# A change to a kernel

A Trainium2 kernel in raw Bass. Each change is traced through the code before it is run; then its result is given, and at the end why.

## The inputs

The reference program's inputs, by name, type and shape:

~~~text
x: float32 [4, 32, 128]
ctx_1024: float32 [4, 512, 128]
L0_xattn_Wq_c: float32 [128, 128]
L0_xattn_bq_c: float32 [128]
L0_xattn_Wk_s: float32 [128, 128]
L0_xattn_bk_s: float32 [128]
L0_xattn_Wv_s: float32 [128, 128]
L0_xattn_bv_s: float32 [128]
L0_xattn_Wq_s: float32 [128, 128]
L0_xattn_bq_s: float32 [128]
L0_xattn_Wk_c: float32 [128, 128]
L0_xattn_bk_c: float32 [128]
L0_xattn_Wv_c: float32 [128, 128]
L0_xattn_bv_c: float32 [128]
L0_xattn_Wg: float32 [128, 256]
L0_xattn_bg: float32 [128]
L0_attn_wq1: float32 [16, 128, 8]
L0_attn_wk1: float32 [16, 128, 8]
L0_attn_wq2: float32 [16, 128, 8]
L0_attn_wk2: float32 [16, 128, 8]
L0_attn_wv: float32 [16, 128, 8]
L0_attn_ln_gamma: float32 [128]
L0_attn_ln_beta: float32 [128]
L0_attn_lamb: float32 []
L0_ffn_ln_w: float32 [128]
L0_ffn_Wg: float32 [128, 8]
L0_ffn_bg: float32 [8]
L0_ffn_W1a: float32 [8, 128, 512]
L0_ffn_b1a: float32 [8, 512]
L0_ffn_W1b: float32 [8, 128, 512]
L0_ffn_b1b: float32 [8, 512]
L0_ffn_W2: float32 [8, 512, 128]
L0_ffn_b2: float32 [8, 128]
L1_xattn_Wq: float32 [128, 128]
L1_xattn_bq: float32 [128]
L1_xattn_Wk: float32 [128, 128]
L1_xattn_bk: float32 [128]
L1_xattn_Wv: float32 [128, 128]
L1_xattn_bv: float32 [128]
L1_xattn_Wo: float32 [128, 128]
L1_xattn_bo: float32 [128]
L1_attn_W_query: float32 [128, 128]
L1_attn_W_key: float32 [128, 128]
L1_attn_W_value: float32 [128, 128]
L1_attn_W_proj: float32 [128, 128]
L1_attn_b_proj: float32 [128]
L1_ffn_up: float32 [8, 256, 128]
L1_ffn_gate: float32 [8, 256, 128]
L1_ffn_down: float32 [8, 128, 256]
L1_ffn_router: float32 [8, 128]
L1_ffn_w_up_s: float32 [256, 128]
L1_ffn_w_gate_s: float32 [256, 128]
L1_ffn_w_down_s: float32 [128, 256]
~~~

## The kernel

This version passes the check below. Parts that the changes do not touch are left out, as marked.

~~~python
from contextlib import ExitStack
import numpy as np
import concourse.bass as bass
from concourse import mybir
F32 = mybir.dt.float32
U32 = mybir.dt.uint32
ALU = mybir.AluOpType
ACT = mybir.ActivationFunctionType
AX = mybir.AxisListType.X
P = 128
B, L, D = 4, 32, 128
NCTX = 512
KC = NCTX // P
H, DH = 16, 8
NJ, HL = 4, 4
QW = D // NJ
E0N, F0 = 8, 512
FC0 = F0 // P
E1N, F1 = 8, 256
FC1 = F1 // P
R = NCTX // L
LO = R // 2 - 1
EPS = 1e-5
RMS_EPS = float(np.finfo(np.float32).eps)
SC0 = float(D) ** -0.5
SCH = float(DH) ** -0.5
(C_BQC, C_BKS, C_BVS, C_BQS, C_BKC, C_BVC, C_BG, C_LNW, C_BQ1, C_BK1, C_BV1) = range(11)
C_B1A = 11
C_B1B = C_B1A + E0N * FC0
N_COLS = C_B1B + E0N * FC0
R_GAMMA, R_BETA, R_BO, R_BPROJ, R_BG, R_LAMB = 0, D, 2 * D, 3 * D, 4 * D, 4 * D + E0N
N_ROWS = R_LAMB + 1
K_ID = 0
K_MF = K_ID + P
K_MQ = K_MF + HL
K_SEL = K_MQ + NJ
K_IOTA = K_SEL + L
K_ALIBI = K_IOTA + E0N
K_MH = K_ALIBI + NJ * L
N_CONST = K_MH + H
MASKED = -1e30
N = dict(start=9, y1=1, qc=2, qp=2, b_s2=2, s2=0, b_p0=1, p0=2, b_pc=0, pc=2, b_s2c=0, b_c2s=0, c2s=1, b_g=5, g=1, b_o0=4, o0=3, y2=1, b_v1=0, v1=0, b_s1=2, s1=0, b_e1=0, e1=2, a1=10, y3=1, b_x=10, b_y4=3, ux=1, ax=0, un=2, ox=5, y5=1, v3=1, s3=3, a3=1, o3=8, y6=1)
def shape_constants():
    k = np.zeros((P, N_CONST), np.float32)
    p = np.arange(P)
    k[:, K_ID:K_ID + P] = np.eye(P)
    k[:, K_MF:K_MF + HL] = (p[:, None] // DH) % HL == np.arange(HL)
    k[:, K_MQ:K_MQ + NJ] = p[:, None] // QW == np.arange(NJ)
    k[:, K_SEL:K_SEL + L] = p[:, None] % L == np.arange(L)
    k[:, K_IOTA:K_IOTA + E0N] = np.arange(E0N)
    k[:, K_MH:K_MH + H] = (p[:, None] // DH == np.arange(H)) * np.float32(SCH)
    slopes = np.float32(2.0) ** (np.float32(-8.0) * np.arange(1, H + 1, dtype=np.float32) / np.float32(H))
    for j in range(NJ):
        for hl in range(HL):
            t = np.arange(L, dtype=np.float32)
            bias = slopes[j * HL + hl] * (t[None, :] - t[:, None])
            bias[t[None, :] > t[:, None]] = MASKED
            k[hl * L:(hl + 1) * L, K_ALIBI + j * L:K_ALIBI + (j + 1) * L] = bias
    return k
def build(nc, A, out):
    with ExitStack() as ctx:
        def sb(name, shape, dt=F32):
            return ctx.enter_context(nc.sbuf_tensor(name, shape, dt))
        class Sems(dict):
            def __missing__(self, name):
                self[name] = ctx.enter_context(nc.semaphore(name))
                return self[name]
        s = Sems()
        x0 = sb("x0", [P, D])
        con = sb("con", [P, N_CONST])
        col = sb("col", [P, N_COLS])
        row = sb("row", [P, N_ROWS])
        w0 = sb("w0", [P, 8, D])
        w1 = sb("w1", [P, 5, D])
        w2 = sb("w2", [P, 8, D])
        wr = sb("wr", [P, 2, E0N])
        b2 = sb("b2", [E0N, D])
        ctxT = sb("ctxT", [P, B * NCTX])
        ctxN = sb("ctxN", [P, B * KC, D])
        wab = sb("wab", [P, E0N, 2, F0])
        wdn = sb("wdn", [P, E0N, FC0, D])
        wgu = sb("wgu", [P, E1N + 1, 2, F1])
        wdo = sb("wdo", [P, E1N + 1, FC1, D])
        ident = con[:, K_ID:K_ID + P]
        mask_f = con[:, K_MF:K_MF + HL]
        mask_q = con[:, K_MQ:K_MQ + NJ]
        sel = con[:, K_SEL:K_SEL + L]
        iota = con[:, K_IOTA:K_IOTA + E0N]
        alibi = con[:, K_ALIBI:K_ALIBI + NJ * L]
        mask_h = con[:, K_MH:K_MH + H]
        def cv(i):
            return col[:, i:i + 1]
        xeT = [t[:, k * NCTX:(k + 1) * NCTX] for t in (ctxN[:].rearrange("p c k -> p (c k)"), ctxT[:]) for k in range(NJ)]
        qbx = [wab[:, b // 2, b % 2].rearrange("p (h t) -> p h t", t=L) for b in range(B)]
        half = sb("half", [P, 1])
        blank = sb("blank", [P, P])
        warm = sb("warm", [P, 1])
        st6 = sb("st6", [P, 6, 6])
        mv = sb("mv", [P, 6, 2])
        ve = sb("ve", [P, 8])
# ... lines 101 to 104 left out
        qcT = sb("qcT", [P, P])
        kcT = sb("kcT", [P, P])
        vc = sb("vc", [P, D])
        qpT = sb("qpT", [P, P])
        qbk = sb("qbk", [P, 1])
        qsT = sb("qsT", [P, 2, P])
        m0 = sb("m0", [P, 4])
        e0 = sb("e0", [P, NCTX])
        p0T = sb("p0T", [P, KC, P])
        pcN = sb("pcN", [P, P])
        pcT = sb("pcT", [P, P])
        c2sT = sb("c2sT", [P, P])
        s2 = sb("s2", [P, 2, L])
        e2 = sb("e2", [P, 2, L])
        p2 = sb("p2", [P, 2, L])
# ... lines 120 to 136 left out
        rc = sb("rc", [P, 2, B * NJ])
        sm3 = sb("sm3", [P, B * NJ])
        mask2 = sb("mask2", [P, HL])
        rm = sb("rm", [P, 2, B, NJ, HL])
        um = sb("um", [P, 2, B, D])
        gl = sb("gl", [P, D])
        xb = sb("xb", [P, D])
        oml = sb("oml", [P, 1])
        tz = sb("tz", [P, D])
        qb3, kb3, ex3, eT3, rm3, um3 = qb[:, 0], kb[:, 0], ex[:, 0], eT[:, 0], rm[:, 0], um[:, 0]
        mx3, rc3 = mx[:, 0], rc[:, 0]
        aT3 = sb("aT3", [P, P])
        kx = sb("kx", [P, B, NCTX])
        vx = sb("vx", [P, B, KC, D])
        qxT = sb("qxT", [P, P])
        nmx = sb("nmx", [P, B * NJ])
        xe = sb("xe", [P, 3, NCTX])
        smx = sb("smx", [P, B * NJ])
        rx = sb("rx", [P, B, NJ])
        uxT = sb("uxT", [P, 2, P])
        rmx = sb("rmx", [P, B, NJ, HL])
        umx = sb("umx", [P, B, D])
        aTx = sb("aTx", [P, P])
        lg = sb("lg", [P, 2, E0N])
        top = sb("top", [P, 2, 8])
        idx = sb("idx", [P, 2, 8], U32)
        idf = sb("idf", [P, 2, 8])
        tw = sb("tw", [P, 6])
        oh = sb("oh", [P, 4, E0N])
        weT = sb("weT", [E0N, P])
        sa = sb("sa", [P, 4, P])
        hT = sb("hT", [P, 2, FC0, P])
        acc = sb("acc", [P, 2, D])
        sa1 = sb("sa1", [P, 3, FC1, P])
        hT1 = sb("hT1", [P, 3, FC1, P])
        acc1 = sb("acc1", [P, 2, D])
        PS = ctx.enter_context(nc.psum_tensor("PS", [P, 8, 512], F32))
        def bs(h):
            return slice(2 * h, 2 * h + 2)
        def gs(h):
            return slice(2 * h * NJ, (2 * h + 2) * NJ)
        T_BANK = (4, 5, 6, 4)
        U_BANK = (0, 1, 5, 7)
        def ab_banks(e, f):
            return (e % 2, 2 + e % 2) if e < E0N - 1 or f < FC0 // 2 else (6, 7)
        def ab_ready(e, f):
            return e + 1 if e < E0N - 1 or f < FC0 // 2 else e + 2
        def bg_bank(u):
            return 2 + u % 2 if u < B else u - B
        block = ctx.enter_context(nc.Block())
        @block.sync
        def _(sp):
            sp.dma_start(x0[:], A["x"]).then_inc(s["x_in"], 16)
            sp.dma_start(con[:], A["con"]).then_inc(s["con_in"], 16)
            sp.dma_start(w0[:, 0:2], A["w0"][:, 0:2]).then_inc(s["w0_in"], 16)
            sp.dma_start(col[:], A["col"]).then_inc(s["col_in"], 16)
            sp.dma_start(ctxT[:], A["ctxT"]).then_inc(s["ctxT_in"], 16)
            sp.dma_start(w0[:, 2:8], A["w0"][:, 2:8]).then_inc(s["w0_rest_in"], 16)
            sp.dma_start(w2[:], A["w2"]).then_inc(s["w2_in"], 16)
            sp.dma_start(ctxN[:], A["ctxN"]).then_inc(s["ctxN_in"], 16)
            sp.dma_start(w1[:], A["w1"]).then_inc(s["w1_in"], 16)
            sp.dma_start(row[:], A["row"].partition_broadcast(P)).then_inc(s["row_in"], 16)
            sp.dma_start(wr[:], A["wr"]).then_inc(s["wr_in"], 16)
            sp.dma_start(b2[:], A["b2"]).then_inc(s["b2_in"], 16)
            for e in range(0, E0N, 2):
                sp.dma_start(wab[:, e:e + 2], A["wab"][:, e:e + 2]).then_inc(s[f"wab{e}_in"], 16)
                sp.dma_start(wdn[:, e:e + 2], A["wdn"][:, e:e + 2]).then_inc(s[f"wdn{e}_in"], 16)
            sp.dma_start(wgu[:], A["wgu"]).then_inc(s["wgu_in"], 16)
            sp.dma_start(wdo[:], A["wdo"]).then_inc(s["wdo_in"], 16)
            sp.wait_ge(s["x"], 5)
            sp.dma_start(out, xs[6][:]).then_inc(s["out_done"], 16)
            sp.wait_ge(s["out_done"], 16)
        @block.gpsimd
        def _(g):
            g.memset(blank[:], 0.0).then_inc(s["blank"], 1)
            g.memset(half[:], -0.5).then_inc(s["half"], 1)
            for tile in (kb, vb):
                last = g.memset(tile[:], 0.0)
            last.then_inc(s["zeros"], 1)
            g.wait_ge(s["half"], 1)
            def rsqrt(k):
                g.wait_ge(s["var"], k + 1)
                g.tensor_tensor(rs[:, k:k + 1], ve[:, k:k + 1], half[:], ALU.pow).then_inc(s["rstd"], 1)
            rsqrt(0)
            rsqrt(1)
            rsqrt(2)
            rsqrt(3)
            rsqrt(4)
            g.wait_ge(s["qxT"], 1)
            for b in range(1, B):
                g.tensor_tensor(qbx[b], qxT[:, b * L:(b + 1) * L].unsqueeze(1).broadcast_to([P, H, L]),
                                mask_h.unsqueeze(2).broadcast_to([P, H, L]), ALU.mult).then_inc(s["qbx"], 1)
            rsqrt(5)
            rsqrt(6)
        @block.vector
        def _(v):
            steps = [0]
            def step():
                steps[0] += 1
                return steps[0]
            def layernorm(k, n):
                src = xs[n]
                v.bn_stats(st6[:, n, :], src[:]).then_inc(s["v_step"], 1)
                v.wait_ge(s["v_step"], step())
                v.bn_aggr(mv[:, n, :], st6[:, n, :]).then_inc(s["v_step"], 1)
                v.wait_ge(s["v_step"], step())
                v.tensor_scalar(ve[:, k:k + 1], mv[:, n, 1:2], EPS, None, ALU.add).then_inc(s["var"], 1)
                v.wait_ge(s["rstd"], k + 1)
                if n:
                    v.wait_ge(s["yN_turned"], n)
                v.tensor_scalar(yN[:], src[:], mv[:, n, 0:1], rs[:, k:k + 1], ALU.subtract, ALU.mult).then_inc(s["yN"], 1)
            v.wait_ge(s["x_in"], 16)
            layernorm(0, 0)
            v.wait_ge(s["yN_turned"], 1)
            v.tensor_copy(yT[:], PS[:, 7, 0:P]).then_inc(s["yT"], 1)
            v.wait_ge(s["col_in"], 16)
            v.wait_ge(s["qc_mm"], 1)
            v.tensor_scalar(qcT[:], PS[:, 7, 0:P], cv(C_BQC), SC0, ALU.add, ALU.mult).then_inc(s["qcT"], 1)
            v.wait_ge(s["qp_mm"], 1)
            v.tensor_copy(qpT[:], PS[:, 7, 0:P]).then_inc(s["qpT"], 1)
            v.tensor_copy(qbk[:], PS[:, 7, P:P + 1]).then_inc(s["qbk"], 1)
            v.tensor_scalar(hbg[:], cv(C_BG), 0.5, None, ALU.mult).then_inc(s["hbg"], 1)
            v.wait_ge(s["zeros"], 1)
            v.tensor_copy(vb[:, :, D:D + NJ], mask_q.unsqueeze(1).broadcast_to([P, B, NJ])).then_inc(s["vb_ones"], 1)
            v.wait_ge(s["s0_mm"], 1)
            v.tensor_reduce(m0[:, 0:1], PS[:, 0, :], AX, ALU.max, negate=True).then_inc(s["v_step"], 1)
            v.wait_ge(s["v_step"], step())
            v.wait_ge(s["qbk"], 1)
            v.scalar_tensor_tensor(m0[:, 1:2], m0[:, 0:1], qbk[:, 0:1], qbk[:], ALU.subtract, ALU.add).then_inc(s["m0b"], 1)
            v.wait_ge(s["s2_mm"], 1)
            sc2 = PS[:, 5, 256:256 + 2 * L].rearrange("p (r s) -> p r s", r=2)
            v.tensor_reduce(m2[:, 0:2], sc2, AX, ALU.max).then_inc(s["v_step"], 1)
            v.wait_ge(s["v_step"], step())
            v.tensor_tensor(s2[:], sc2, m2[:, 0:2].unsqueeze(2).broadcast_to([P, 2, L]), ALU.subtract).then_inc(s["s2"], 1)
            v.wait_ge(s["e0"], 1)
            v.reciprocal(m0[:, 3:4], m0[:, 2:3]).then_inc(s["r0"], 1)
            v.wait_ge(s["e2"], 1)
            v.tensor_reduce(m2[:, 2:4], e2[:], AX, ALU.add).then_inc(s["v_step"], 1)
            v.wait_ge(s["v_step"], step())
            v.reciprocal(m2[:, 4:6], m2[:, 2:4]).then_inc(s["v_step"], 1)
            v.wait_ge(s["v_step"], step())
            v.tensor_tensor(p2[:], e2[:], m2[:, 4:6].unsqueeze(2).broadcast_to([P, 2, L]), ALU.mult).then_inc(s["p2"], 1)
            v.wait_ge(s["p0_turned"], 1)
            v.tensor_copy(p0T[:, 0:2, :], PS[:, 4, 0:2 * P].rearrange("p (c k) -> p c k", c=2)).then_inc(s["p0T_a"], 1)
            v.wait_ge(s["p2"], 1)
            v.tensor_tensor(pa[:], p2[:, 0, :], p2[:, 1, :], ALU.add).then_inc(s["v_step"], 1)
            v.wait_ge(s["v_step"], step())
            v.transpose(paT[:], pa[:]).then_inc(s["v_step"], 1)
            v.wait_ge(s["v_step"], step())
            v.tensor_tensor(paBD[:].rearrange("p (b i) -> p b i", b=B), paT[:].unsqueeze(1).broadcast_to([P, B, L]),
                            mask_q.unsqueeze(2).broadcast_to([P, B, L]), ALU.mult).then_inc(s["paBD"], 1)
            v.wait_ge(s["pc_mm"], 1)
            v.wait_ge(s["r0"], 1)
            v.tensor_scalar(pcN[:], PS[:, 0, 0:P], m0[:, 3:4], None, ALU.mult).then_inc(s["pcN"], 1)
            v.wait_ge(s["pc_turned"], 1)
            v.tensor_copy(pcT[:], PS[:, 1, 0:P]).then_inc(s["pcT"], 1)
            v.wait_ge(s["s2c_mm"], 1)
            v.tensor_scalar(s2cT[:], PS[:, 5, 384:384 + P], 0.5, cv(C_BVC), ALU.mult, ALU.add).then_inc(s["s2cT"], 1)
            v.wait_ge(s["c2s_mm"], 1)
            v.tensor_scalar(c2sT[:], PS[:, 7, 0:P], cv(C_BVS), None, ALU.add).then_inc(s["c2sT"], 1)
            v.wait_ge(s["c2sT"], 1)
            v.wait_ge(s["s2cT"], 1)
            v.tensor_tensor(dif[:], c2sT[:], s2cT[:], ALU.subtract).then_inc(s["v_step"], 1)
            v.wait_ge(s["v_step"], step())
            v.scalar_tensor_tensor(base[:], dif[:], 0.5, s2cT[:], ALU.mult, ALU.add).then_inc(s["base"], 1)
            v.wait_ge(s["th"], 1)
            v.scalar_tensor_tensor(td[:], dif[:], 0.5, th[:], ALU.mult, ALU.mult).then_inc(s["v_step"], 1)
            v.wait_ge(s["v_step"], step())
            v.wait_ge(s["base"], 1)
            v.tensor_tensor(oT0[:], td[:], base[:], ALU.add).then_inc(s["oT0"], 1)
            v.wait_ge(s["o0_turned"], 1)
            v.tensor_tensor(xs[1][:], PS[:, 4, 0:P], x0[:], ALU.add).then_inc(s["x"], 1)
            v.wait_ge(s["x"], 1)
            layernorm(1, 1)
            v.wait_ge(s["yN_turned"], 2)
            v.tensor_copy(yT[:], PS[:, 7, 0:P]).then_inc(s["yT"], 1)
            def spread(dst, src):
                return v.tensor_tensor(dst, src.rearrange("p (b t) -> p b t", b=B).unsqueeze(2).broadcast_to([P, B, HL, L]),
                                       mask_f.unsqueeze(1).unsqueeze(3).broadcast_to([P, B, HL, L]), ALU.mult)
            def softmax_in(dst, peak, src):
                sc = src.rearrange("p (g s) -> p g s", s=L)
                v.tensor_reduce(peak, sc, AX, ALU.max).then_inc(s["v_step"], 1)
                v.wait_ge(s["v_step"], step())
                return v.tensor_tensor(dst.rearrange("p b (j s) -> p (b j) s", s=L), sc,
                                       peak.unsqueeze(2).broadcast_to([P, peak.shape[1], L]), ALU.subtract)
            def products(bank):
                return PS[:, bank, 0:2 * (D + NJ)].rearrange("p (b w) -> p b w", b=2)
            def normaliser(norm, inv, sums, mask):
                v.reciprocal(inv.rearrange("p (b j) -> p b j", b=2), sums).then_inc(s["v_step"], 1)
                v.wait_ge(s["v_step"], step())
                v.tensor_tensor(norm.rearrange("p b j h -> p (b j) h"), mask.unsqueeze(1).broadcast_to([P, 2 * NJ, HL]),
                                inv.unsqueeze(2).broadcast_to([P, 2 * NJ, HL]), ALU.mult).then_inc(s["v_step"], 1)
                return step()
            def blocks(dst, u, norm):
                return v.tensor_tensor(dst.rearrange("p b (g d) -> p b g d", d=DH), u[:, :, 0:D].rearrange("p b (g d) -> p b g d", d=DH),
                                       norm.rearrange("p b j h -> p b (j h)").unsqueeze(3).broadcast_to([P, 2, H, DH]),
                                       ALU.mult)
            v.wait_ge(s["q12_mm"], 1)
            spread(qb[:, 0], PS[:, 6, 0:P]).then_inc(s["qb"], 1)
            v.wait_ge(s["q12_mm"], 2)
            spread(qb[:, 1], PS[:, 7, 0:P]).then_inc(s["qb"], 1)
            v.wait_ge(s["row_in"], 16)
# ... lines 339 to 356 left out
            v.wait_ge(s["a1_mm"], 1)
            a1 = PS[:, 2, 0:D]
            v.bn_stats(st6[:, 5, :], a1).then_inc(s["v_step"], 1)
            v.wait_ge(s["v_step"], step())
            v.bn_aggr(mv[:, 5, :], st6[:, 5, :]).then_inc(s["v_step"], 1)
            v.wait_ge(s["v_step"], step())
            v.tensor_scalar(ve[:, 2:3], mv[:, 5, 1:2], EPS, None, ALU.add).then_inc(s["var"], 1)
            v.wait_ge(s["gl"], 1)
            v.scalar_tensor_tensor(tz[:], a1, mv[:, 5, 0:1], gl[:], ALU.subtract, ALU.mult).then_inc(s["v_step"], 1)
            v.wait_ge(s["v_step"], step())
            v.wait_ge(s["xb"], 1)
# ... lines 368 to 378 left out
            v.wait_ge(s["yN_turned"], 3)
            v.tensor_scalar(yT[:], PS[:, 7, 0:P], cv(C_LNW), None, ALU.mult).then_inc(s["yT"], 1)
            def route(n, bias):
                v.wait_ge(s["lg_mm"], n + 1)
                lgp = PS[:, 6, 0:E0N]
                if bias is None:
                    v.tensor_copy(lg[:, n], lgp).then_inc(s["lg"], 1)
                else:
                    v.tensor_tensor(lg[:, n], lgp, bias, ALU.add).then_inc(s["lg"], 1)
                v.wait_ge(s["lg"], n + 1)
                v.max(top[:, n], lg[:, n]).then_inc(s["v_step"], 1)
# ... lines 390 to 407 left out
            def gate0(e, f):
                n = e * FC0 + f
                v.wait_ge(s["ab_mm"], ab_ready(e, f))
                v.wait_ge(s["sa"], n + 1)
                if e >= 2 and f == 0:
                    v.wait_ge(s["y_mm"], e - 1)
                v.scalar_tensor_tensor(hT[:, e % 2, f], PS[:, ab_banks(e, f)[1], f * P:(f + 1) * P],
                                       cv(C_B1B + n), sa[:, n % 4], ALU.add, ALU.mult).then_inc(s["hT"], 1)
            def add0(e):
                v.wait_ge(s["y_mm"], e + 1)
                v.wait_ge(s["acc"], e + 1)
                v.scalar_tensor_tensor(acc[:, (e + 1) % 2] if e < E0N - 1 else xs[3][:],
                                       PS[:, 4 + e % 2, 0:D], oh[:, 2, e:e + 1], acc[:, e % 2],
                                       ALU.mult, ALU.add).then_inc(s["acc"], 1)
# ... lines 422 to 437 left out
            v.wait_ge(s["qx_mm"], 1)
            v.scalar_tensor_tensor(qbx[0], PS[:, 7, 0:L].unsqueeze(1).broadcast_to([P, H, L]), cv(C_BQ1),
                                   mask_h.unsqueeze(2).broadcast_to([P, H, L]), ALU.add, ALU.mult).then_inc(s["qbx0"], 1)
            v.tensor_scalar(qxT[:], PS[:, 7, 0:P], cv(C_BQ1), None, ALU.add).then_inc(s["qxT"], 1)
            def peak(n):
                v.wait_ge(s["sx_mm"], n + 1)
                v.tensor_reduce(nmx[:, n:n + 1], PS[:, n % NJ, :], AX, ALU.max, negate=True).then_inc(s["nmx"], 1)
            def turned(n):
                v.wait_ge(s["xe_turned"], n + 1)
                if n >= 2 * NJ:
                    v.wait_ge(s["ux_mm"], n // NJ - 1)
                w = slice(0, NCTX if n < B * NJ - 1 else NCTX // 2)
                v.tensor_copy(xeT[n % (2 * NJ)][:, w], PS[:, 5, w]).then_inc(s["xeT_odd"], 1)
            def own_a(b):
                v.wait_ge(s["ux_mm"], b + 1)
                v.tensor_copy(uxT[:, b % 2], PS[:, 6 + b % 2, 0:P]).then_inc(s["uxT"], 1)
                v.reciprocal(rx[:, b], smx[:, b * NJ:(b + 1) * NJ]).then_inc(s["v_step"], 1)
                v.wait_ge(s["v_step"], step())
                v.tensor_tensor(rmx[:, b], rx[:, b].unsqueeze(2).broadcast_to([P, NJ, HL]),
                                mask_q.unsqueeze(1).broadcast_to([P, NJ, HL]), ALU.mult).then_inc(s["rmx"], 1)
            def own_b(b):
                v.wait_ge(s["rmx"], b + 1)
                v.wait_ge(s["ux_turned"], b + 1)
                v.tensor_tensor(umx[:, b].rearrange("p (g d) -> p g d", d=DH),
                                PS[:, 6 + b % 2, P:2 * P].rearrange("p (g d) -> p g d", d=DH),
                                rmx[:, b].rearrange("p j h -> p (j h)").unsqueeze(2).broadcast_to([P, H, DH]),
                                ALU.mult).then_inc(s["umx"], 1)
            def own_c(b):
                v.wait_ge(s["ax_mm"], b + 1)
                v.tensor_scalar(aTx[:, b * L:(b + 1) * L], PS[:, 6 + b % 2, 2 * P:2 * P + L], cv(C_BV1), None, ALU.add).then_inc(s["aTx"], 1)
            v.tensor_tensor(tz[:], xs[3][:], row[:, R_BO:R_BO + D], ALU.add).then_inc(s["x3b"], 1)
            for n in range(B * NJ + 1):
# ... lines 470 to 500 left out
                v.wait_ge(s["v_step"], step())
                ready[h] = normaliser(rm3[:, bs(h)], rc3[:, gs(h)], sm3[:, gs(h)].rearrange("p (b j) -> p b j", b=2), mask_q)
            for h in range(2):
                v.wait_ge(s["u3_mm"], h + 1)
                v.wait_ge(s["v_step"], ready[h])
                blocks(um3[:, bs(h)], products(5 + h), rm3[:, bs(h)]).then_inc(s["um3"], 1)
            v.wait_ge(s["a3_mm"], 1)
            v.tensor_copy(aT3[:], PS[:, 4, 0:P]).then_inc(s["aT3"], 1)
            v.tensor_tensor(tz[:], xs[4][:], row[:, R_BPROJ:R_BPROJ + D], ALU.add).then_inc(s["v_step"], 1)
            v.wait_ge(s["v_step"], step())
            v.wait_ge(s["o3_mm"], 1)
            v.tensor_tensor(xs[5][:], PS[:, 7, 0:P], tz[:], ALU.add).then_inc(s["x"], 1)
            v.wait_ge(s["x"], 4)
            layernorm(6, 5)
            v.wait_ge(s["yN_turned"], 6)
            v.tensor_copy(yT[:], PS[:, 7, 0:P]).then_inc(s["yT"], 1)
            route(1, None)
            v.wait_ge(s["idf"], 2)
            v.tensor_scalar(oh[:, 3], iota, idf[:, 1, 0:1], None, ALU.is_equal).then_inc(s["oh3"], 1)
            for n in range(E1N + 2):
                if n <= E1N:
                    v.wait_ge(s["sa1"], n + 1)
                    if n >= 3:
                        v.wait_ge(s["y1_mm"], n - 2)
                    v.tensor_tensor(hT1[:, n % 3], PS[:, n % 4, 256:512].rearrange("p (f t) -> p f t", f=FC1),
                                    sa1[:, n % 3], ALU.mult).then_inc(s["hT1"], 1)
                if n >= 1:
                    k = n - 1
                    v.wait_ge(s["y1_mm"], k + 1)
                    src = PS[:, 4 + k % 2, 0:D]
                    if k == 0:
                        v.tensor_tensor(acc1[:, 0], src, xs[5][:], ALU.add).then_inc(s["acc1"], 1)
                    else:
                        v.wait_ge(s["acc1"], k)
                        v.wait_ge(s["oh3"], 1)
                        last = v.scalar_tensor_tensor(acc1[:, k % 2] if k < E1N else xs[6][:], src, oh[:, 3, k - 1:k],
                                                      acc1[:, (k - 1) % 2], ALU.mult, ALU.add)
                        last.then_inc(s["acc1"] if k < E1N else s["x"], 1)
        @block.scalar
        def _(a):
            def bg_out(u):
                a.wait_ge(s["bg_mm"], u + 1)
                src = PS[:, bg_bank(u), :]
                if u < B:
                    a.activation(kx[:, u], src, ACT.Identity, bias=cv(C_BK1)).then_inc(s["bg_out"], 1)
                else:
                    a.activation(vx[:, u - B].rearrange("p c k -> p (c k)"), src, ACT.Copy).then_inc(s["bg_out"], 1)
            values = vb[:, :, 0:D].rearrange("p b (j w) -> p b j w", j=NJ)
            def diagonal(dst, src):
                for q in range(NJ):
                    r = slice(q * QW, (q + 1) * QW)
                    last = a.activation(dst[r, :, q], src[r], ACT.Copy)
                return last
            a.wait_ge(s["half"], 1)
            a.activation(warm[:], half[:], ACT.Exp)
            a.wait_ge(s["col_in"], 16)
            a.wait_ge(s["kc_mm"], 1)
            a.activation(kcT[:], PS[:, 6, 0:P], ACT.Identity, bias=cv(C_BKC)).then_inc(s["kcT"], 1)
            a.wait_ge(s["qs_mm"], 1)
            a.activation(qsT[:].rearrange("p r t -> p (r t)"), PS[:, 4, 0:2 * P], ACT.Identity, bias=cv(C_BQS)).then_inc(s["qsT"], 1)
            a.wait_ge(s["m0b"], 1)
            a.activation(e0[:], PS[:, 0, :], ACT.Exp, bias=m0[:, 1:2], accum_out=m0[:, 2:3]).then_inc(s["e0"], 1)
            a.wait_ge(s["vc_mm"], 1)
            a.activation(vc[:], PS[:, 7, 0:P], ACT.Copy).then_inc(s["vc"], 1)
            a.wait_ge(s["s2"], 1)
            a.activation(e2[:], s2[:], ACT.Exp, scale=SC0).then_inc(s["e2"], 1)
            a.wait_ge(s["p0_turned"], 1)
            a.activation(p0T[:, 2:4, :], PS[:, 6, 0:2 * P].rearrange("p (c k) -> p c k", c=2), ACT.Copy).then_inc(s["p0T_b"], 1)
            a.wait_ge(s["g_mm"], 1)
            a.wait_ge(s["hbg"], 1)
            a.activation(th[:], PS[:, 6, 0:P], ACT.Tanh, bias=hbg[:, 0:1], scale=0.5).then_inc(s["th"], 1)
            for u in range(3):
                bg_out(u)
            a.wait_ge(s["zeros"], 1)
            for n in range(2):
                a.wait_ge(s["k12_mm"], n + 1)
                diagonal(kb[:, n], PS[:, 5 - n, 0:P].rearrange("p (b s) -> p b s", b=B)).then_inc(s["kb"], 1)
            a.wait_ge(s["v1_mm"], 1)
            diagonal(values, PS[:, 0, 0:P].rearrange("p (b w) -> p b w", b=B)).then_inc(s["vb"], 1)
            def exp1(k):
                n, h = divmod(k, 2)
                part = ex[:, n, bs(h)].rearrange("p b k -> p (b k)")
                a.wait_ge(s["ex1_sub"], k + 1)
                a.activation(part, part, ACT.Exp, scale=SCH).then_inc(s["ex1"], 1)
            def turned1(k):
                n, h = divmod(k, 2)
                a.wait_ge(s["e1_turned"], k + 1)
                a.activation(eT[:, n, bs(h)].rearrange("p b k -> p (b k)"), PS[:, T_BANK[k], 0:2 * P], ACT.Copy).then_inc(s["eT"], 1)
            exp1(0)
            for k in range(3):
                exp1(k + 1)
                turned1(k)
            turned1(3)
            bg_out(3)
            a.wait_ge(s["tw_d"], 1)
            a.activation(tw[:, 1:2], tw[:, 0:1], ACT.Exp).then_inc(s["tw_e"], 1)
            for e in range(E0N):
                for f in range(FC0):
                    n = e * FC0 + f
                    a.wait_ge(s["ab_mm"], ab_ready(e, f))
                    if n >= 4:
                        a.wait_ge(s["hT"], n - 3)
                    a.activation(sa[:, n % 4], PS[:, ab_banks(e, f)[0], f * P:(f + 1) * P], ACT.Silu, bias=cv(C_B1A + n)).then_inc(s["sa"], 1)
            def ex_tile(n):
                a.wait_ge(s["nmx"], n + 1)
                if n >= 3:
                    a.wait_ge(s["xe_turned"], n - 2)
                a.activation(xe[:, n % 3], PS[:, n % NJ, :], ACT.Exp, bias=nmx[:, n:n + 1],
                             accum_out=smx[:, n:n + 1]).then_inc(s["xe"], 1)
            def turned(n):
                a.wait_ge(s["xe_turned"], n + 1)
                if n >= 2 * NJ:
                    a.wait_ge(s["ux_mm"], n // NJ - 1)
                a.activation(xeT[n % (2 * NJ)], PS[:, 4, :], ACT.Copy).then_inc(s["xeT_even"], 1)
            for u in range(B, 2 * B):
                bg_out(u)
            for n in range(B * NJ + 1):
                if n < B * NJ:
                    ex_tile(n)
                if n % 2:
                    turned(n - 1)
            a.wait_ge(s["xe_turned"], B * NJ)
            half_tile = slice(NCTX // 2, NCTX)
            a.activation(xeT[2 * NJ - 1][:, half_tile], PS[:, 0, half_tile], ACT.Copy).then_inc(s["xeT_last"], 1)
            a.wait_ge(s["k3_mm"], 1)
            diagonal(kb3, PS[:, 5, 0:P].rearrange("p (b s) -> p b s", b=B)).then_inc(s["kb"], 1)
            a.wait_ge(s["v3_mm"], 1)
            diagonal(values, PS[:, 4, 0:P].rearrange("p (b w) -> p b w", b=B)).then_inc(s["vb3"], 1)
            for h in range(2):
                part = ex3[:, 2 * h:2 * h + 2].rearrange("p b k -> p (b k)")
                a.wait_ge(s["ex3_sub"], h + 1)
                a.activation(part, part, ACT.Exp, scale=SCH).then_inc(s["ex3"], 1)
            for h in range(2):
                a.wait_ge(s["e3_turned"], h + 1)
                a.activation(eT3[:, 2 * h:2 * h + 2].rearrange("p b k -> p (b k)"), PS[:, 2 + h, 0:2 * P], ACT.Copy).then_inc(s["eT3"], 1)
            for n in range(E1N + 1):
                a.wait_ge(s["gu_mm"], n + 1)
                if n >= 3:
                    a.wait_ge(s["hT1"], n - 2)
                a.activation(sa1[:, n % 3], PS[:, n % 4, 0:256].rearrange("p (f t) -> p f t", f=FC1), ACT.Silu).then_inc(s["sa1"], 1)
        @block.tensor
        def _(t):
            def mm(o, lhsT, rhs, start=True, stop=True):
                return t.matmul(o, lhsT, rhs, start=start, stop=stop, skip_group_check=True)
            def turn_y(n):
                t.wait_ge(s["yN"], n)
                t.transpose(PS[:, 7, 0:P], yN[:], ident).then_inc(s["yN_turned"], 1)
            def fill(bank, n):
                for _ in range(n):
                    mm(PS[:, bank, 0:P], blank[:], blank[:])
            piece = [0]
            def bg(n):
                for k in range(piece[0], piece[0] + n):
                    u, c = divmod(k, KC)
                    if k == 0:
                        t.wait_ge(s["w2_in"], 16)
                    if 2 <= u < B and c == 0:
                        t.wait_ge(s["bg_out"], u - 1)
                    part = ctxT[:, (u % B) * NCTX + c * P:(u % B) * NCTX + (c + 1) * P]
                    o = PS[:, bg_bank(u), c * P:(c + 1) * P]
                    last = mm(o, w2[:, 1], part) if u < B else mm(o, part, w2[:, 2])
                    if c == KC - 1:
                        last.then_inc(s["bg_mm"], 1)
                piece[0] += n
            t.wait_ge(s["blank"], 1)
            fill(1, N["start"])
            t.wait_ge(s["con_in"], 16)
            turn_y(1)
            fill(1, N["y1"])
            t.wait_ge(s["w0_in"], 16)
            t.wait_ge(s["yT"], 1)
            mm(PS[:, 7, 0:P], w0[:, 0], yT[:]).then_inc(s["qc_mm"], 1)
            fill(1, N["qc"])
            t.wait_ge(s["qcT"], 1)
            mm(PS[:, 7, 0:P], w0[:, 1], qcT[:])
            mm(PS[:, 7, P:P + 1], qcT[:], cv(C_BKS)).then_inc(s["qp_mm"], 1)
            fill(1, N["qp"])
            t.wait_ge(s["ctxT_in"], 16)
            t.wait_ge(s["qpT"], 1)
            for b in range(B):
                last = mm(PS[b * L:(b + 1) * L, 0, :], qpT[:, b * L:(b + 1) * L], ctxT[:, b * NCTX:(b + 1) * NCTX])
            last.then_inc(s["s0_mm"], 1)
            t.wait_ge(s["w0_rest_in"], 16)
            mm(PS[:, 6, 0:P], w0[:, 4], yT[:]).then_inc(s["kc_mm"], 1)
            near = ctxT[:].rearrange("c (b i r) -> c r b i", b=B, r=R)
            for r in range(2):
                last = mm(PS[:, 4, r * P:(r + 1) * P], w0[:, 3], near[:, LO + r])
            last.then_inc(s["qs_mm"], 1)
            t.wait_ge(s["qsT"], 1)
            t.wait_ge(s["kcT"], 1)
            for r in range(2):
                for b in range(B):
                    last = mm(PS[b * L:(b + 1) * L, 5, 256 + r * L:256 + (r + 1) * L],
                              qsT[:, r, b * L:(b + 1) * L], kcT[:, b * L:(b + 1) * L])
            last.then_inc(s["s2_mm"], 1)
            t.wait_ge(s["qbk"], 1)
            mm(PS[:, 7, 0:P], yT[:], w0[:, 5]).then_inc(s["vc_mm"], 1)
            bg(N["b_s2"])
            fill(1, N["s2"])
            t.wait_ge(s["e0"], 1)
            for c in range(KC):
                last = t.transpose(PS[:, 4 + 2 * (c // 2), (c % 2) * P:(c % 2 + 1) * P], e0[:, c * P:(c + 1) * P], ident)
            last.then_inc(s["p0_turned"], 1)
            bg(N["b_p0"])
            fill(1, N["p0"])
            t.wait_ge(s["p0T_a"], 1)
            t.wait_ge(s["p0T_b"], 1)
            t.wait_ge(s["ctxN_in"], 16)
            for c in range(KC):
                for b in range(B):
                    last = mm(PS[b * L:(b + 1) * L, 0, 0:D], p0T[:, c, b * L:(b + 1) * L], ctxN[:, b * KC + c],
                              start=(c == 0), stop=(c == KC - 1))
            last.then_inc(s["pc_mm"], 1)
            bg(N["b_pc"])
            fill(1, N["pc"])
            t.wait_ge(s["pcN"], 1)
            t.transpose(PS[:, 1, 0:P], pcN[:], ident).then_inc(s["pc_turned"], 1)
            t.wait_ge(s["paBD"], 1)
            t.wait_ge(s["vc"], 1)
            mm(PS[:, 5, 384:384 + P], vc[:], paBD[:]).then_inc(s["s2c_mm"], 1)
            bg(N["b_s2c"])
            t.wait_ge(s["pcT"], 1)
            mm(PS[:, 7, 0:P], w0[:, 2], pcT[:]).then_inc(s["c2s_mm"], 1)
            bg(N["b_c2s"])
            fill(1, N["c2s"])
            t.wait_ge(s["s2cT"], 1)
            t.wait_ge(s["c2sT"], 1)
            mm(PS[:, 6, 0:P], w0[:, 7], s2cT[:], stop=False)
            mm(PS[:, 6, 0:P], w0[:, 6], c2sT[:], start=False).then_inc(s["g_mm"], 1)
            bg(N["b_g"])
            fill(1, N["g"])
            t.wait_ge(s["oT0"], 1)
            t.transpose(PS[:, 4, 0:P], oT0[:], ident).then_inc(s["o0_turned"], 1)
            bg(N["b_o0"])
            fill(1, N["o0"])
            turn_y(2)
            fill(1, N["y2"])
            t.wait_ge(s["yT"], 2)
            t.wait_ge(s["w1_in"], 16)
            mm(PS[:, 6, 0:P], w1[:, 0], yT[:]).then_inc(s["q12_mm"], 1)
            mm(PS[:, 5, 0:P], w1[:, 1], yT[:]).then_inc(s["k12_mm"], 1)
            mm(PS[:, 7, 0:P], w1[:, 2], yT[:]).then_inc(s["q12_mm"], 1)
            mm(PS[:, 4, 0:P], w1[:, 3], yT[:]).then_inc(s["k12_mm"], 1)
            def values_mm(bank, w):
                for b in range(B):
                    for q in range(NJ):
                        last = mm(PS[q * L:(q + 1) * L, bank, b * QW:(b + 1) * QW], yT[:, b * L:(b + 1) * L], w[:, q * QW:(q + 1) * QW])
                return last
            values_mm(0, w1[:, 4]).then_inc(s["v1_mm"], 1)
            bg(N["b_v1"])
            fill(1, N["v1"])
            for n in range(2):
                t.wait_ge(s["qb"], n + 1)
                t.wait_ge(s["kb"], n + 1)
                for b in range(B):
                    last = mm(PS[:, 6 + n, b * P:(b + 1) * P], qb[:, n, b].rearrange("p h t -> p (h t)"),
                              kb[:, n, b].rearrange("p j s -> p (j s)"))
                last.then_inc(s["s1_mm"], 1)
            bg(N["b_s1"])
            fill(1, N["s1"])
            def turn1(k):
                n, h = divmod(k, 2)
                t.wait_ge(s["ex1"], k + 1)
                if k == 3:
                    t.wait_ge(s["eT"], 1)
                for b in range(2):
                    last = t.transpose(PS[:, T_BANK[k], b * P:(b + 1) * P], ex[:, n, 2 * h + b], ident)
                last.then_inc(s["e1_turned"], 1)
            def products(bank, eT_of, h):
                for b in range(2):
                    last = mm(PS[:, bank, b * (D + NJ):(b + 1) * (D + NJ)], eT_of[:, 2 * h + b], vb[:, 2 * h + b])
                return last
            def value1(k):
                t.wait_ge(s["eT"], k + 1)
                products(U_BANK[k], eT[:, k // 2], k % 2).then_inc(s["u1_mm"], 1)
            turn1(0)
            turn1(1)
            bg(N["b_e1"])
            fill(1, N["e1"])
            t.wait_ge(s["vb"], 1)
            t.wait_ge(s["vb_ones"], 1)
# ... lines 782 to 794 left out
            bg(B * KC - piece[0])
            fill(1, N["a1"])
            turn_y(3)
            fill(1, N["y3"])
            t.wait_ge(s["yT"], 3)
            t.wait_ge(s["wr_in"], 16)
# ... lines 801 to 814 left out
            def down0(e):
                if e % 2 == 0:
                    t.wait_ge(s[f"wdn{e}_in"], 16)
                if e >= 2:
                    t.wait_ge(s["acc"], e)
                for f in range(FC0):
                    t.wait_ge(s["hT"], FC0 * e + f + 1)
                    last = mm(PS[:, 4 + e % 2, 0:D], hT[:, e % 2, f], wdn[:, e, f], start=(f == 0), stop=(f == FC0 - 1))
                last.then_inc(s["y_mm"], 1)
            up0(0)
            for e in range(E0N):
# ... lines 826 to 831 left out
                if e == 0:
                    t.wait_ge(s["weT"], 1)
                    t.wait_ge(s["b2_in"], 16)
                    mm(PS[:, 6, 0:P], weT[:], b2[:]).then_inc(s["b2_mm"], 1)
            bg(N["b_x"])
            turn_y(4)
            bg(N["b_y4"])
            t.wait_ge(s["yT"], 4)
            mm(PS[:, 7, 0:P], w2[:, 0], yT[:]).then_inc(s["qx_mm"], 1)
# ... lines 841 to 843 left out
            def score(n):
                b, j = divmod(n, NJ)
                if b and j == 0:
                    t.wait_ge(s["qbx"], b)
                if n < NJ:
                    t.wait_ge(s["bg_out"], B + n + 1)
                else:
                    t.wait_ge(s["xe"], n - NJ + 1)
                mm(PS[:, j, :], qbx[b][:, j * HL:(j + 1) * HL].rearrange("p h t -> p (h t)"), kx[:, b]).then_inc(s["sx_mm"], 1)
            def copied(n):
                if n == B * NJ - 1:
                    t.wait_ge(s["xeT_last"], 1)
                t.wait_ge(s["xeT_odd"] if n % 2 else s["xeT_even"], n // 2 + 1)
            def turn(n):
                t.wait_ge(s["xe"], n + 1)
                if n >= 2:
                    copied(n - 2)
                for c in range(KC):
                    bank = 0 if n == B * NJ - 1 and c >= KC // 2 else 4 + n % 2
                    last = t.transpose(PS[:, bank, c * P:(c + 1) * P], xe[:, n % 3, c * P:(c + 1) * P], ident)
                last.then_inc(s["xe_turned"], 1)
            def values(b):
                if b >= 2:
                    t.wait_ge(s["aTx"], b - 1)
                for n in range(NJ * b, NJ * (b + 1)):
                    copied(n)
                for c in range(KC):
                    for j in range(NJ):
                        q = slice(j * QW, (j + 1) * QW)
                        last = mm(PS[q, 6 + b % 2, 0:P], vx[:, b, c, q], xeT[(NJ * b + j) % (2 * NJ)][:, c * P:(c + 1) * P],
                                  start=(c == 0), stop=(c == KC - 1))
                last.then_inc(s["ux_mm"], 1)
            def unturn(b):
                t.wait_ge(s["uxT"], b + 1)
                t.transpose(PS[:, 6 + b % 2, P:2 * P], uxT[:, b % 2], ident).then_inc(s["ux_turned"], 1)
            def fold(b):
                t.wait_ge(s["umx"], b + 1)
                mm(PS[:, 6 + b % 2, 2 * P:2 * P + L], umx[:, b], sel).then_inc(s["ax_mm"], 1)
# ... lines 882 to 895 left out
            unturn(B - 2)
            fill(3, N["ux"])
            fold(B - 2)
            values(B - 1)
            unturn(B - 1)
            fill(3, N["un"])
            fold(B - 1)
            fill(3, N["ax"])
            t.wait_ge(s["aTx"], B)
            mm(PS[:, 5, 0:P], aTx[:], w2[:, 3]).then_inc(s["ox_mm"], 1)
            for h in range(2):
                mm(PS[:, h, 0:2 * P].rearrange("p (b k) -> p b k", b=2), ident, alibi.unsqueeze(1).broadcast_to([P, 2, NJ * L]),
                   stop=False)
            fill(3, N["ox"])
            turn_y(5)
            fill(3, N["y5"])
            t.wait_ge(s["yT"], 5)
            mm(PS[:, 6, 0:P], w2[:, 4], yT[:]).then_inc(s["q3_mm"], 1)
            mm(PS[:, 5, 0:P], w2[:, 5], yT[:]).then_inc(s["k3_mm"], 1)
            values_mm(4, w2[:, 6]).then_inc(s["v3_mm"], 1)
            fill(3, N["v3"])
            t.wait_ge(s["qb3"], 1)
            t.wait_ge(s["kb"], 3)
            for b in range(B):
                last = mm(PS[:, b // 2, b % 2 * P:(b % 2 + 1) * P], qb3[:, b].rearrange("p h t -> p (h t)"),
                          kb3[:, b].rearrange("p j s -> p (j s)"), start=False)
                if b % 2:
                    last.then_inc(s["s3_mm"], 1)
            fill(3, N["s3"])
            for b in range(B):
                if b % 2 == 0:
# ... lines 927 to 938 left out
            last.then_inc(s["a3_mm"], 1)
            fill(3, N["a3"])
            t.wait_ge(s["aT3"], 1)
            mm(PS[:, 7, 0:P], aT3[:], w2[:, 7]).then_inc(s["o3_mm"], 1)
            fill(3, N["o3"])
            turn_y(6)
            fill(3, N["y6"])
            t.wait_ge(s["yT"], 6)
            mm(PS[:, 6, 0:E0N], yT[:], wr[:, 1]).then_inc(s["lg_mm"], 1)
            t.wait_ge(s["wgu_in"], 16)
            t.wait_ge(s["wdo_in"], 16)
            def up1(n):
                if n >= 4:
                    t.wait_ge(s["hT1"], n - 3)
                for k in range(2):
                    for f in range(FC1):
                        last = mm(PS[:, n % 4, (k * FC1 + f) * P:(k * FC1 + f + 1) * P], wgu[:, n, k, f * P:(f + 1) * P], yT[:])
                last.then_inc(s["gu_mm"], 1)
            def down1(n):
                if n >= 2:
                    t.wait_ge(s["acc1"], n - 1)
                t.wait_ge(s["hT1"], n + 1)
                for f in range(FC1):
                    last = mm(PS[:, 4 + n % 2, 0:D], hT1[:, n % 3, f], wdo[:, n, f], start=(f == 0), stop=(f == FC1 - 1))
                last.then_inc(s["y1_mm"], 1)
# ... lines 964 to 969 left out
def kernel(**inputs):
    import concourse.bacc as bacc
    from concourse.bass_utils import run_bass_kernel_spmd
    I = {k: np.asarray(a) for k, a in inputs.items()}
    ctx = I["ctx_1024"].reshape(B * NCTX, D)
    def stack(*ws):
        return np.stack(ws, 1)
    def heads(w):
        return w.transpose(1, 0, 2).reshape(D, D)
    def chunks(w):
        return w.reshape(w.shape[0], -1, P, w.shape[2]).transpose(2, 0, 1, 3)
# ... lines 981 to 987 left out
    arrays = {
# ... lines 989 to 991 left out
        "row": np.concatenate([I["L0_attn_ln_gamma"], I["L0_attn_ln_beta"], I[x1 + "bo"], I["L1_attn_b_proj"],
                               I["L0_ffn_bg"], I["L0_attn_lamb"].reshape(1)]),
        "w0": stack(I[x0 + "Wq_c"].T, I[x0 + "Wk_s"], I[x0 + "Wv_s"].T, I[x0 + "Wq_s"].T, I[x0 + "Wk_c"].T,
                    I[x0 + "Wv_c"].T, I[x0 + "Wg"][:, :D].T, I[x0 + "Wg"][:, D:].T),
        "w1": stack(*[heads(I["L0_attn_" + n]) for n in ("wq1", "wk1", "wq2", "wk2", "wv")]),
# ... lines 997 to 1000 left out
        "ctxT": ctx.T,
        "ctxN": ctx.reshape(B * KC, P, D).transpose(1, 0, 2),
        "wab": np.stack([I["L0_ffn_W1a"], I["L0_ffn_W1b"]]).transpose(2, 1, 0, 3),
        "wdn": chunks(I["L0_ffn_W2"]),
# ... lines 1005 to 1008 left out
    A = {}
    for name, a in arrays.items():
        arrays[name] = a = np.ascontiguousarray(a)
        A[name] = nc.dram_tensor(f"in_{name}", a.shape, mybir.dt.from_np(a.dtype), kind="ExternalInput").ap()
    out = nc.dram_tensor("out_x", (P, D), F32, kind="ExternalOutput").ap()
# ... lines 1014 to 1017 left out
~~~

## The check

Each version is built for the chip and then run in the instruction-level simulator with its race detector on. The run must end, and the outputs must be finite and agree with the reference within bounds. A version can fail by a data race, a semaphore race, a deadlock, NaN or inf, wrong values, a read of memory that it has not written, or a refusal by the build. The simulator fills memory that was never written with NaN and refuses most reads of bytes that still belong to an earlier tile.

## Change 1, to the kernel above

~~~diff
--- before.py
+++ after.py
@@ -39,7 +39,7 @@
 K_MH = K_ALIBI + NJ * L
 N_CONST = K_MH + H
 MASKED = -1e30
-N = dict(start=9, y1=1, qc=2, qp=2, b_s2=2, s2=0, b_p0=1, p0=2, b_pc=0, pc=2, b_s2c=0, b_c2s=0, c2s=1, b_g=5, g=1, b_o0=4, o0=3, y2=1, b_v1=0, v1=0, b_s1=2, s1=0, b_e1=0, e1=2, a1=10, y3=1, b_x=10, b_y4=3, ux=1, ax=0, un=2, ox=5, y5=1, v3=1, s3=3, a3=1, o3=8, y6=1)
+N = dict(start=9, y1=1, qc=2, qp=2, b_s2=0, s2=4, b_p0=0, p0=1, b_pc=0, pc=2, b_s2c=0, b_c2s=0, c2s=1, b_g=5, g=1, b_o0=4, o0=3, y2=1, b_v1=0, v1=0, b_s1=2, s1=0, b_e1=0, e1=2, a1=10, y3=1, b_x=10, b_y4=3, ux=1, ax=0, un=2, ox=5, y5=1, v3=1, s3=3, a3=1, o3=8, y6=1)
 def shape_constants():
     k = np.zeros((P, N_CONST), np.float32)
     p = np.arange(P)
@@ -192,8 +192,8 @@
             sp.dma_start(col[:], A["col"]).then_inc(s["col_in"], 16)
             sp.dma_start(ctxT[:], A["ctxT"]).then_inc(s["ctxT_in"], 16)
             sp.dma_start(w0[:, 2:8], A["w0"][:, 2:8]).then_inc(s["w0_rest_in"], 16)
+            sp.dma_start(ctxN[:], A["ctxN"]).then_inc(s["ctxN_in"], 16)
             sp.dma_start(w2[:], A["w2"]).then_inc(s["w2_in"], 16)
-            sp.dma_start(ctxN[:], A["ctxN"]).then_inc(s["ctxN_in"], 16)
             sp.dma_start(w1[:], A["w1"]).then_inc(s["w1_in"], 16)
             sp.dma_start(row[:], A["row"].partition_broadcast(P)).then_inc(s["row_in"], 16)
             sp.dma_start(wr[:], A["wr"]).then_inc(s["wr_in"], 16)
@@ -263,6 +263,8 @@
             v.wait_ge(s["v_step"], step())
             v.wait_ge(s["qbk"], 1)
             v.scalar_tensor_tensor(m0[:, 1:2], m0[:, 0:1], qbk[:, 0:1], qbk[:], ALU.subtract, ALU.add).then_inc(s["m0b"], 1)
+            v.wait_ge(s["p0_turned"], 1)
+            v.tensor_copy(p0T[:, 0:2, :], PS[:, 4, 0:2 * P].rearrange("p (c k) -> p c k", c=2)).then_inc(s["p0T_a"], 1)
             v.wait_ge(s["s2_mm"], 1)
             sc2 = PS[:, 5, 256:256 + 2 * L].rearrange("p (r s) -> p r s", r=2)
             v.tensor_reduce(m2[:, 0:2], sc2, AX, ALU.max).then_inc(s["v_step"], 1)
@@ -276,8 +278,6 @@
             v.reciprocal(m2[:, 4:6], m2[:, 2:4]).then_inc(s["v_step"], 1)
             v.wait_ge(s["v_step"], step())
             v.tensor_tensor(p2[:], e2[:], m2[:, 4:6].unsqueeze(2).broadcast_to([P, 2, L]), ALU.mult).then_inc(s["p2"], 1)
-            v.wait_ge(s["p0_turned"], 1)
-            v.tensor_copy(p0T[:, 0:2, :], PS[:, 4, 0:2 * P].rearrange("p (c k) -> p c k", c=2)).then_inc(s["p0T_a"], 1)
             v.wait_ge(s["p2"], 1)
             v.tensor_tensor(pa[:], p2[:, 0, :], p2[:, 1, :], ALU.add).then_inc(s["v_step"], 1)
             v.wait_ge(s["v_step"], step())
@@ -556,16 +556,16 @@
             a.wait_ge(s["col_in"], 16)
             a.wait_ge(s["kc_mm"], 1)
             a.activation(kcT[:], PS[:, 6, 0:P], ACT.Identity, bias=cv(C_BKC)).then_inc(s["kcT"], 1)
-            a.wait_ge(s["qs_mm"], 1)
-            a.activation(qsT[:].rearrange("p r t -> p (r t)"), PS[:, 4, 0:2 * P], ACT.Identity, bias=cv(C_BQS)).then_inc(s["qsT"], 1)
             a.wait_ge(s["m0b"], 1)
             a.activation(e0[:], PS[:, 0, :], ACT.Exp, bias=m0[:, 1:2], accum_out=m0[:, 2:3]).then_inc(s["e0"], 1)
+            a.wait_ge(s["qs_mm"], 1)
+            a.activation(qsT[:].rearrange("p r t -> p (r t)"), PS[:, 3, 0:2 * P], ACT.Identity, bias=cv(C_BQS)).then_inc(s["qsT"], 1)
+            a.wait_ge(s["p0_turned"], 1)
+            a.activation(p0T[:, 2:4, :], PS[:, 6, 0:2 * P].rearrange("p (c k) -> p c k", c=2), ACT.Copy).then_inc(s["p0T_b"], 1)
             a.wait_ge(s["vc_mm"], 1)
             a.activation(vc[:], PS[:, 7, 0:P], ACT.Copy).then_inc(s["vc"], 1)
             a.wait_ge(s["s2"], 1)
             a.activation(e2[:], s2[:], ACT.Exp, scale=SC0).then_inc(s["e2"], 1)
-            a.wait_ge(s["p0_turned"], 1)
-            a.activation(p0T[:, 2:4, :], PS[:, 6, 0:2 * P].rearrange("p (c k) -> p c k", c=2), ACT.Copy).then_inc(s["p0T_b"], 1)
             a.wait_ge(s["g_mm"], 1)
             a.wait_ge(s["hbg"], 1)
             a.activation(th[:], PS[:, 6, 0:P], ACT.Tanh, bias=hbg[:, 0:1], scale=0.5).then_inc(s["th"], 1)
@@ -684,15 +684,8 @@
             mm(PS[:, 6, 0:P], w0[:, 4], yT[:]).then_inc(s["kc_mm"], 1)
             near = ctxT[:].rearrange("c (b i r) -> c r b i", b=B, r=R)
             for r in range(2):
-                last = mm(PS[:, 4, r * P:(r + 1) * P], w0[:, 3], near[:, LO + r])
+                last = mm(PS[:, 3, r * P:(r + 1) * P], w0[:, 3], near[:, LO + r])
             last.then_inc(s["qs_mm"], 1)
-            t.wait_ge(s["qsT"], 1)
-            t.wait_ge(s["kcT"], 1)
-            for r in range(2):
-                for b in range(B):
-                    last = mm(PS[b * L:(b + 1) * L, 5, 256 + r * L:256 + (r + 1) * L],
-                              qsT[:, r, b * L:(b + 1) * L], kcT[:, b * L:(b + 1) * L])
-            last.then_inc(s["s2_mm"], 1)
             t.wait_ge(s["qbk"], 1)
             mm(PS[:, 7, 0:P], yT[:], w0[:, 5]).then_inc(s["vc_mm"], 1)
             bg(N["b_s2"])
@@ -701,6 +694,13 @@
             for c in range(KC):
                 last = t.transpose(PS[:, 4 + 2 * (c // 2), (c % 2) * P:(c % 2 + 1) * P], e0[:, c * P:(c + 1) * P], ident)
             last.then_inc(s["p0_turned"], 1)
+            t.wait_ge(s["qsT"], 1)
+            t.wait_ge(s["kcT"], 1)
+            for r in range(2):
+                for b in range(B):
+                    last = mm(PS[b * L:(b + 1) * L, 5, 256 + r * L:256 + (r + 1) * L],
+                              qsT[:, r, b * L:(b + 1) * L], kcT[:, b * L:(b + 1) * L])
+            last.then_inc(s["s2_mm"], 1)
             bg(N["b_p0"])
             fill(1, N["p0"])
             t.wait_ge(s["p0T_a"], 1)
~~~

### Trace

1. Hunks in order.
   - `N`: `b_s2` 2→0, `s2` 0→4, `b_p0` 1→0, `p0` 2→1. These are counts of `bg` pieces and `fill` matmuls, so they touch `bg_mm` and banks 1, 2 and 3.
   - sync: the `ctxN` load is issued before `w2`; each keeps its own semaphore.
   - vector: the `p0_turned` wait and the `p0T[:, 0:2]` copy from bank 4 move ahead of the `s2_mm` work.
   - scalar: `qsT` comes after `e0` and reads bank 3 instead of 4; the `p0T[:, 2:4]` copy (bank 6) comes before `vc`.
   - tensor: the qs matmuls write bank 3; the s2 matmuls (bank 5) with their `qsT`/`kcT` waits move after the e0 transposes.

2. DMA order. `ctxN_in` is awaited before `pc_mm`, and `w2_in` in `bg` at `k == 0`. Each semaphore has one DMA adding 16, so the swap changes no value that a wait can see.

3. Does the moved s2 block create a cycle? The tensor queue goes: qs, vc, fill(4), wait `e0`, transposes, `p0_turned`, wait `qsT` and `kcT`, s2. Scalar does `kcT`, waits `m0b`, then `e0`, `qs_mm`, `qsT`, `p0_turned`. Vector reaches `m0b` from `s0_mm` and `qbk` alone, then waits `p0_turned`, then `s2_mm`. `e0` needs only `m0b`, the transposes need only `e0`, and `qsT` follows `e0` on scalar. The chain runs forward with no loop.

4. Banks in that stretch. The transposes write bank 6, which scalar read for `kcT`; `kcT` precedes `e0` on scalar's FIFO queue, and tensor waits `e0`. Bank 4 no longer holds qs. While s2 writes bank 5, vector reads bank 4 and scalar bank 6, so no bank is shared. `pc_mm` into bank 0 follows the `e0` wait and both `p0T` waits.

5. Does bank 3 collide with `bg`? `bg_bank(1)` is 3, first written at k = 4. Tensor has passed `t.wait_ge(s["qsT"], 1)` before any `bg` piece now, so scalar's read of bank 3 is finished. That line closes it.

6. Do the matmuls of s2 and s2c in bank 5 disturb each other? s2c starts columns 384 onward after the wait on `paBD`, which vector computes after reading the s2 scores. `first_mm` clears bits, not data, by the Trainium skill's PSUM page, and nothing accumulates across the two groups. Closed.

7. The count of `bg` pieces. Before the change: 2 (`b_s2`) + 1 (`b_p0`) + 0 + 0 + 0 + 5 (`b_g`) + 4 (`b_o0`) + 0 (`b_v1`) = 12 before the s1 matmuls. After: 0 + 0 + 0 + 0 + 0 + 5 + 4 + 0 = 9.
   `u, c = divmod(k, KC)` with KC = 4, and `bg_mm` rises only at `c == KC - 1`: k = 3, 7, 11. Twelve pieces give `bg_mm` = 3; nine end at k = 8 (u = 2, c = 0) and give 2.

8. Do the nine pieces themselves run? k = 0..4 in `bg(5)` touch u = 0 and the first piece of u = 1. k = 8 waits `bg_out` ≥ 1. Scalar supplies that in `bg_out(0)` after `th`, which needs `g_mm`, already issued. The nine complete.

9. Who needs a third `bg_mm`? Scalar runs `for u in range(3): bg_out(u)` right after `th`. `bg_out(0)` waits 1, `bg_out(1)` waits 2, `bg_out(2)` does `a.wait_ge(s["bg_mm"], u + 1)`, that is 3. Only after that loop does scalar reach `diagonal(kb[:, n], ...).then_inc(s["kb"], 1)`.

10. Can tensor issue k = 11 before it needs `kb`? After `bg(N["b_o0"])` it does turn_y(2), the q/k/v projections, `bg(0)` and `fill(1, 0)`. Then for n = 0 come `t.wait_ge(s["qb"], 1)` and `t.wait_ge(s["kb"], 1)`. The next pieces are `bg(N["b_s1"])` = k 9, 10, placed behind that wait; k = 11 comes only in `bg(B * KC - piece[0])` later still.
   Tensor therefore holds at `kb` ≥ 1 with `bg_mm` = 2, while scalar holds at `bg_mm` ≥ 3 with `kb` = 0. `bg_mm` is incremented in `bg` alone, and the first `kb` increment comes from the diagonal that scalar has not reached. No other queue breaks the cycle.

11. Left-out lines: vector's 339 to 356 and tensor's 782 to 794 lie past these two blocked points or on another queue, so they do not bear on it.

12. Weighing. The moved attention block, bank 3 and the DMA order close. The piece budget falls from 12 to 9, and a circular wait between tensor and scalar follows on every schedule, with no earlier fault found. The forecast is a deadlock at the `kb`/`bg_mm` pair.

Verdict before the run: it deadlocks (chance of passing: 3 in 100).

### Result

The version deadlocked.

~~~text
DeadlockException: Deadlock detected!
simulate(): machine quiescent with 38 timeline(s) still parked — deadlock:
  core 0 I-1046: parked on SemWait { wait: SyncWait { sync_type: semaphore, id: 232, ant_name: Some("kb"), wait_mode: sem_ge_imm, wait_value: Some(1), wait_reg: None }, receive_overhead_ns: 29 }
  core 0 I-191: parked on SemWait { wait: SyncWait { sync_type: semaphore, id: 171, ant_name: Some("s1_mm"), wait_mode: sem_ge_imm, wait_value: Some(1), wait_reg: None }, receive_overhead_ns: 7 }
[cut]
~~~

## Trying a fix

Step 10 found it: `I-1046` is tensor's wait `kb` ≥ 1; `I-191`, on `s1_mm` ≥ 1, is likely vector's in left-out lines, downstream. Scalar's `bg_mm` ≥ 3 wait is not printed. `b_g=8` supplies the three pieces dropped in `N`, so k = 11 precedes the `kb` wait.

~~~diff
--- before.py
+++ after.py
@@ -40,5 +40,5 @@
 N_CONST = K_MH + H
 MASKED = -1e30
-N = dict(start=9, y1=1, qc=2, qp=2, b_s2=0, s2=4, b_p0=0, p0=1, b_pc=0, pc=2, b_s2c=0, b_c2s=0, c2s=1, b_g=5, g=1, b_o0=4, o0=3, y2=1, b_v1=0, v1=0, b_s1=2, s1=0, b_e1=0, e1=2, a1=10, y3=1, b_x=10, b_y4=3, ux=1, ax=0, un=2, ox=5, y5=1, v3=1, s3=3, a3=1, o3=8, y6=1)
+N = dict(start=9, y1=1, qc=2, qp=2, b_s2=0, s2=4, b_p0=0, p0=1, b_pc=0, pc=2, b_s2c=0, b_c2s=0, c2s=1, b_g=8, g=1, b_o0=4, o0=3, y2=1, b_v1=0, v1=0, b_s1=2, s1=0, b_e1=0, e1=2, a1=10, y3=1, b_x=10, b_y4=3, ux=1, ax=0, un=2, ox=5, y5=1, v3=1, s3=3, a3=1, o3=8, y6=1)
 def shape_constants():
     k = np.zeros((P, N_CONST), np.float32)
~~~

`bg(8)` issues k = 0 to 7 without a `bg_out` wait, and `bg(4)` issues k = 8 to 11, as before the change. `bg_mm` therefore reaches 3 before the `kb` wait, and every later piece keeps its old place. Bank 3 is first written at k = 4, after tensor's `qsT` wait. The remaining risk is a second fault that the deadlock hid; the moved waits and banks show none. Chance of passing: 94 in 100.

The patched version passed the check.

The run confirms that twelve pieces before the `kb` wait free both queues (not run on a chip). The patch cures the fault and keeps the moves and bank 3. It gives up part of the trimming: three more pieces stand ahead of the `oT0` wait. By the printed lines, `b_o0=7` or `b_v1=3` would also serve. "Bank 3 is first written at k = 4" is false: the qs matmuls write it earlier; k = 4 is `bg`'s first write there. Naming vector's left-out lines was a guess.

## Why change 1 failed

The code sets the rule: `bg_mm` rises only on a tile's last piece, so the pieces ahead of a wait, divided by `KC` and rounded down, bound what scalar can be promised before it. Before change 1, 2 + 1 + 5 + 4 = 12 pieces stood ahead of tensor's `kb` wait and gave the 3 that `bg_out(2)` awaits; change 1 left nine, which give 2.

A chip would be harmed too (not run): the Trainium skill's page on debugging hangs names an unsatisfiable set of semaphore waits as a cause of hangs.

The trace in hindsight. The forecast before the run was right. Steps 7, 9 and 10 decided it, and they hold.

Step 5's "first written at k = 4" holds only for `bg`'s writes, since the qs matmuls write bank 3 earlier; the `qsT` wait still covers scalar's read.

Step 3 has three false phrases. "`e0` needs only `m0b`": on scalar's queue it also stands behind `half`, `col_in` and `kc_mm`. "from `s0_mm` and `qbk` alone": vector also passes earlier waits such as `zeros` and a `v_step` wait. "the transposes need only `e0`": on tensor's queue they also stand behind `w0_rest_in` and `qbk`. None of these closes a loop, so the finding stands.

In step 10, "k = 11 comes only in" the later `bg` call rests partly on the left-out tensor lines; they lie behind the `kb` wait either way. The patched version keeps the moved s2 block, bank 3 and the DMA order, and it passed, so the check found no fault in them.

To carry over. When a change retunes how many background pieces are issued between dependent stages, total the pieces ahead of each wait and compare the completion count they reach with what the other engine demands before it can satisfy that wait.
